# A change to a kernel

A Trainium2 kernel in Tile for eight cores. Each change is traced through the code before it is run; then its result is given, and at the end why.

## The inputs

From the reference program:

~~~python
kernel_name = 'mk_prb_d1_jaxref_r4_5be171'
~~~

The reference program's inputs, by name, type and shape, before any split over the cores:

~~~text
L0_attn_x: bfloat16 [8, 512, 256]
L0_attn_WQ: bfloat16 [256, 256]
L0_attn_WK: bfloat16 [256, 256]
L0_attn_WV: bfloat16 [256, 256]
L0_attn_WO: bfloat16 [256, 256]
L0_ffn_Wq: bfloat16 [16, 256, 64]
L0_ffn_Wk: bfloat16 [16, 256, 64]
L0_ffn_Wv: bfloat16 [16, 8, 256, 64]
L0_ffn_Wo: bfloat16 [16, 8, 64, 256]
L0_ffn_Wsel_v: bfloat16 [16, 8, 256]
L0_ffn_Wsel_o: bfloat16 [16, 8, 256]
L0_ffn_ln1_g: bfloat16 [256]
L0_ffn_ln1_b: bfloat16 [256]
L0_ffn_ln2_g: bfloat16 [256]
L0_ffn_ln2_b: bfloat16 [256]
L0_ffn_W1: bfloat16 [256, 1024]
L0_ffn_b1: bfloat16 [1024]
L0_ffn_W2: bfloat16 [1024, 256]
L0_ffn_b2: bfloat16 [256]
~~~

## The kernel

This version passes the check below.

~~~python
import numpy as np
import concourse.bass as bass
import concourse.tile as tile
from concourse import mybir
from concourse.masks import make_identity
FP32 = mybir.dt.float32
BF16 = mybir.dt.bfloat16
ACT = mybir.ActivationFunctionType
ALU = mybir.AluOpType
AX = mybir.AxisListType
SHIFT = 16.0
def input_shard_spec():
    return {"L0_attn_x": (("core_a", "core_b", "hbm"), None, None)}
def _rope_tables():
    half = 16
    inv = 10000.0 ** (-np.arange(half, dtype=np.float64) / half)
    ang = np.arange(512, dtype=np.float64)[None, :] * inv[:, None]
    cos = np.tile(np.cos(ang), (8, 1)).astype(np.float32)
    sin = np.tile(np.sin(ang), (8, 1)).astype(np.float32)
    return cos, sin
def kernel(tc, ins, outs):
    nc = tc.nc
    out = outs[0]
    x_d = ins["L0_attn_x"]
    cos_np, sin_np = _rope_tables()
    cos_d = nc.inline_tensor(cos_np, name="rope_cos")
    sin_d = nc.inline_tensor(sin_np, name="rope_sin")
    from contextlib import ExitStack
    with ExitStack() as es:
        def sb(name, bufs=1):
            return es.enter_context(tc.sbuf_pool(name=name, bufs=bufs))
        const = sb("const")
        wts = sb("wts")
        act = sb("act")
        wvp = sb("wvp", 6)
        wop = sb("wop", 3)
        gbp = sb("gbp", 4)
        work = sb("work", 2)
        ypool = sb("ypool", 2)
        vpool = sb("vpool", 5)
        ppool = sb("ppool", 2)
        small = sb("small", 4)
        dram = es.enter_context(tc.tile_pool(name="dram", bufs=1, space=bass.MemoryType.DRAM))
        early_es = ExitStack()
        early = early_es.enter_context(tc.sbuf_pool(name="early", bufs=1))
        early2 = early_es.enter_context(tc.sbuf_pool(name="early2", bufs=2))
        psA = es.enter_context(tc.psum_pool(name="psA", bufs=1))
        ps2 = es.enter_context(tc.psum_pool(name="ps2", bufs=2))
        def ld(out_, in_):
            return nc.sync.dma_start(out=out_, in_=in_)
        ident = const.tile([128, 128], BF16, name="ident")
        make_identity(nc, ident[:])
        ones = const.tile([128, 64], BF16, name="ones")
        nc.gpsimd.memset(ones[:], 1.0)
        tie = const.tile([128, 16, 8], FP32, name="tie")
        for e in range(8):
            nc.gpsimd.memset(tie[:, :, e], -1e-6 * e)
        epsb = const.tile([128, 1], FP32, name="epsb")
        nc.gpsimd.memset(epsb[:], 1e-5)
        shb = const.tile([128, 1], FP32, name="shb")
        nc.gpsimd.memset(shb[:], -SHIFT)
        nc.scalar.preload_act_table_set("natural_log_exp_and_others")
        xs = act.tile([128, 4, 256], BF16, name="xs")
        ld(xs[:], x_d[0].rearrange("(t p) d -> p t d", p=128))
        wsel = wts.tile([128, 2, 256], BF16, name="wsel")
        ld(wsel[:, 0, :], ins["L0_ffn_Wsel_v"].rearrange("h e d -> (h e) d"))
        ld(wsel[:, 1, :], ins["L0_ffn_Wsel_o"].rearrange("h e d -> (h e) d"))
        wk = early.tile([128, 16, 2, 64], BF16, name="wk")
        wq = early.tile([128, 16, 2, 64], BF16, name="wq")
        wqr = early.tile([128, 2, 4, 256], BF16, name="wqr")
        wkr = early.tile([128, 2, 4, 256], BF16, name="wkr")
        def load_qk_w(w_, n_):
            ld(w_[:].rearrange("a h j p -> a h (j p)"),
               ins[n_].rearrange("h (a j) p -> a h (j p)", j=2))
        def perm_qk_w(copy, wr, w_):
            for part in range(2):
                copy(wr[:, :, part, :].rearrange("a j (h i) -> a j h i", h=16),
                     w_[:, :, :, 16 * part:16 * part + 16].rearrange("a h j i -> a j h i"))
            copy(wr[:, :, 2:4, :].rearrange("a j c m -> a j (c m)").rearrange("a j (h i) -> a j h i", h=16),
                 w_[:, :, :, 32:64].rearrange("a h j i -> a j h i"))
        cos = const.tile([128, 512], BF16, name="cos")
        sin = const.tile([128, 512], BF16, name="sin")
        nc.gpsimd.dma_start(out=cos[:], in_=cos_d[:])
        nc.gpsimd.dma_start(out=sin[:], in_=sin_d[:])
        wv_t = {}
        def load_wv(h):
            t = wvp.tile([128, 8, 128], BF16, name="wv")
            ld(t[:], ins["L0_ffn_Wv"][h].rearrange("e (a j) p -> a e (j p)", j=2))
            wv_t[h] = t
        load_qk_w(wk, "L0_ffn_Wk")
        load_wv(0)
        load_wv(1)
        load_qk_w(wq, "L0_ffn_Wq")
        w1q = wts.tile([128, 2, 256], BF16, name="w1q")
        w1k = wts.tile([128, 2, 256], BF16, name="w1k")
        w1v = wts.tile([128, 2, 256], BF16, name="w1v")
        for w_, n_ in ((w1q, "L0_attn_WQ"), (w1k, "L0_attn_WK"), (w1v, "L0_attn_WV")):
            ld(w_[:], ins[n_].rearrange("(a j) c -> a j c", j=2))
        w1o = wts.tile([128, 4, 256], BF16, name="w1o")
        nc.gpsimd.memset(w1o[:], 0.0)
        wo_src = ins["L0_attn_WO"].rearrange("(g i r) c -> i r g c", g=4, i=4, r=16)
        for i in range(4):
            ld(w1o[32 * i:32 * i + 16, :, :], wo_src[i])
        w1qp = wts.tile([128, 2, 16, 32], BF16, name="w1qp")
        w1kp = wts.tile([128, 2, 16, 32], BF16, name="w1kp")
        for wp, w_ in ((w1qp, w1q), (w1kp, w1k)):
            nc.gpsimd.memset(wp[:], 0.0)
        load_wv(2)
        load_wv(3)
        V1 = act.tile([128, 4, 16, 32], BF16, name="V1")
        nc.gpsimd.memset(V1[:], 0.0)
        man = tc.manual_schedule(engines={mybir.EngineType.PE, mybir.EngineType.Activation, mybir.EngineType.DVE,
                                          mybir.EngineType.Pool})
        man.__enter__()
        def ln_stats(src_ap):
            st = small.tile([128, 6], FP32, name="bst")
            nc.vector.bn_stats(out=st[:], in_=src_ap)
            mv = small.tile([128, 2], FP32, name="bmv")
            nc.vector.bn_aggr(out=mv[:], in_=st[:])
            lg = small.tile([128, 1], FP32, name="blg")
            nc.scalar.activation(out=lg[:], in_=mv[:, 1:2], func=ACT.Ln, bias=epsb[:])
            rs = small.tile([128, 1], FP32, name="brs")
            nc.scalar.activation(out=rs[:], in_=lg[:], func=ACT.Exp, scale=-0.5)
            return mv, rs
        xn = act.tile([128, 4, 256], FP32, name="xn")
        xT = act.tile([128, 2, 512], BF16, name="xT")
        xTl = act.tile([128, 2, 512], BF16, name="xTl")
        wselT = wts.tile([128, 2, 256], BF16, name="wselT")
        pw = ps2.tile([128, 2, 256], BF16, name="Y")
        for g in range(2):
            for j in range(2):
                nc.tensor.transpose(pw[:, j, 128 * g:128 * g + 128], wsel[:, g, j::2], ident[:])
        nc.vector.tensor_copy(wselT[:], pw[:])
        for t in range(4):
            mv, rs = ln_stats(xs[:, t, :])
            nc.vector.tensor_scalar(out=xn[:, t, :], in0=xs[:, t, :], scalar1=mv[:, 0:1], scalar2=rs[:],
                                    op0=ALU.subtract, op1=ALU.mult)
            xhi = work.tile([128, 256], BF16, name="xhi")
            xlo = work.tile([128, 256], BF16, name="xlo")
            nc.vector.tensor_copy(xhi[:], xn[:, t, :])
            nc.vector.tensor_sub(xlo[:], xn[:, t, :], xhi[:])
            pt = ps2.tile([128, 2, 2, 128], BF16, name="S")
            for k, src in ((0, xhi), (1, xlo)):
                for j in range(2):
                    nc.tensor.transpose(pt[:, k, j, :], src[:, j::2], ident[:])
            nc.vector.tensor_copy(xT[:, :, 128 * t:128 * t + 128], pt[:, 0])
            nc.scalar.copy(xTl[:, :, 128 * t:128 * t + 128], pt[:, 1])
        gv = act.tile([128, 4, 128], FP32, name="gv")
        go = act.tile([128, 4, 128], BF16, name="go")
        logit = [act.tile([128, 4, 16, 8], FP32, name=f"logit{g}") for g in range(2)]
        def gate(g, dst):
            l4 = logit[g][:].rearrange("p t h e -> p (t h) e")
            lf = logit[g][:].rearrange("p t h e -> p (t h e)")
            m1 = early.tile([128, 64, 1], FP32, name="gm1")
            nc.vector.reduce_max(m1[:], l4, axis=AX.X)
            k1 = early.tile([128, 64, 8], FP32, name="gk1")
            nc.vector.tensor_tensor(k1[:], l4, m1[:].to_broadcast([128, 64, 8]), op=ALU.is_ge)
            nc.vector.scalar_tensor_tensor(k1[:], k1[:], -1e30, l4, op0=ALU.mult, op1=ALU.add)
            m2 = early.tile([128, 64, 1], FP32, name="gm2")
            nc.vector.reduce_max(m2[:], k1[:], axis=AX.X)
            k2 = early.tile([128, 64, 8], FP32, name="gk2")
            nc.vector.tensor_tensor(k2[:], l4, m2[:].to_broadcast([128, 64, 8]), op=ALU.is_ge)
            ex = early.tile([128, 512], FP32, name="gex")
            nc.scalar.activation(out=ex[:], in_=lf, func=ACT.Exp, scale=-1.0)
            nc.gpsimd.tensor_scalar(out=ex[:], in0=ex[:], scalar1=1e18, scalar2=None, op0=ALU.min)
            nc.scalar.activation(out=ex[:], in_=ex[:], func=ACT.Ln, bias=1.0)
            nc.scalar.activation(out=ex[:], in_=ex[:], func=ACT.Exp, scale=-1.0)
            nc.vector.tensor_mul(dst[:].rearrange("p t e -> p (t e)"), ex[:], k2[:].rearrange("p h e -> p (h e)"))
        for t in range(4):
            pl = ps2.tile([128, 2, 16, 8], FP32, name="S")
            ts = slice(128 * t, 128 * t + 128)
            n = 0
            for src in (xT, xTl):
                for j in range(2):
                    nc.tensor.matmul(pl[:].rearrange("p a h e -> p (a h e)"), src[:, j, ts], wselT[:, j, :],
                                     start=(n == 0), stop=(n == 3))
                    n += 1
            nc.vector.tensor_add(logit[0][:, t], pl[:, 0], tie[:])
            nc.vector.tensor_add(logit[1][:, t], pl[:, 1], tie[:])
        gate(0, gv)
        goT = act.tile([128, 512], BF16, name="goT")
        goT_d = dram.tile([128, 512], BF16, name="goT_d")
        def go_transpose():
            pg = ps2.tile([128, 512], BF16, name="S")
            for t in range(4):
                nc.tensor.transpose(pg[:, 128 * t:128 * t + 128], go[:, t, :], ident[:])
            nc.scalar.copy(goT[:], pg[:])
            ld(goT_d[:], goT[:])
        vts = {}
        ygs = {}
        def v_half(c, t, hh):
            if t == 0 and hh == 0:
                vts[c] = vpool.tile([128, 4, 2, 64], BF16, name="vt")
            vt = vts[c]
            ts = slice(128 * t, 128 * t + 128)
            if hh == 0:
                ygs[c] = ypool.tile([128, 2, 512], BF16, name="yg")
            yg = ygs[c]
            h = 2 * c + hh
            y = ps2.tile([128, 512], FP32, name="Y")
            for j in range(2):
                nc.tensor.matmul(y[:], xT[:, j, ts], wv_t[h][:, :, 64 * j:64 * j + 64],
                                 start=(j == 0), stop=(j == 1))
            nc.vector.tensor_tensor(
                yg[:, hh, :].rearrange("p (e q) -> p e q", e=8), y[:].rearrange("p (e q) -> p e q", e=8),
                gv[:, t, 8 * h:8 * h + 8].unsqueeze(2).to_broadcast([128, 8, 64]), op=ALU.mult)
            if hh == 1:
                a1 = ypool.tile([128, 2, 256], BF16, name="a1")
                nc.vector.tensor_add(a1[:], yg[:, :, 0:256], yg[:, :, 256:512])
                a2 = ypool.tile([128, 2, 128], BF16, name="a2")
                nc.vector.tensor_add(a2[:], a1[:, :, 0:128], a1[:, :, 128:256])
                nc.vector.tensor_add(vt[:, t], a2[:, :, 0:64], a2[:, :, 64:128])
        def v_unit(c, t):
            v_half(c, t, 0)
            v_half(c, t, 1)
        qk_d = [dram.tile([16, 64, 512], BF16, name=f"qk_d{i}") for i in range(2)]
        kq = act.tile([128, 16, 512], BF16, name="kq")
        kT = kq[:, 0:8, :]
        qT = kq[:, 8:16, :]
        flip = [0]
        def proj_bank():
            flip[0] = (flip[0] + 1) % 4
            if flip[0] < 2:
                return ps2.tile([128, 512], FP32, name="S")
            return psA.tile([128, 512], FP32, name="PV" if flip[0] == 2 else "SM")
        def proj(lhs, rhs, dst):
            pp = proj_bank()
            for j in range(2):
                nc.tensor.matmul(pp[:], lhs(j), rhs(j), start=(j == 0), stop=(j == 1))
            nc.scalar.copy(dst, pp[:])
        def rot(w_, a, part):
            e = early2.tile([128, 512], BF16, name=f"ro{part}")
            proj(lambda j: w_[:, j, part, 128 * a:128 * a + 128], lambda j: xT[:, j, :], e[:])
            return e
        def rope(qi, a, A, B):
            for eng, out_, ca, cb, op, r0 in ((nc.vector, "ra", cos, sin, "sub", 0), (nc.gpsimd, "rb", sin, cos, "add", 16)):
                r = early2.tile([128, 512], BF16, name=out_)
                t2 = early2.tile([128, 512], BF16, name="t" + out_)
                eng.tensor_mul(r[:], A[:], ca[:])
                eng.tensor_mul(t2[:], B[:], cb[:])
                (eng.tensor_sub if op == "sub" else eng.tensor_add)(r[:], r[:], t2[:])
                ld(qk_d[qi][8 * a:8 * a + 8, r0:r0 + 16, :], r[:])
        def pas(qi, w_, a2):
            e = early2.tile([128, 512], BF16, name="pas")
            proj(lambda j: w_[:, j, 2 + a2 // 2, 128 * (a2 % 2):128 * (a2 % 2) + 128], lambda j: xT[:, j, :], e[:])
            ld(qk_d[qi][4 * a2:4 * a2 + 4, 32:64, :], e[:])
        perm_qk_w(nc.scalar.copy, wkr, wk)
        perm_qk_w(nc.gpsimd.tensor_copy, wqr, wq)
        for wp, w_ in ((w1qp, w1q), (w1kp, w1k)):
            nc.gpsimd.tensor_copy(wp[:, :, :, 0:16], w_[:].rearrange("a j (h r) -> a j h r", h=16))
        vq = [(c, t) for c in range(3) for t in range(4)]
        def next_v():
            if vq:
                v_unit(*vq.pop(0))
        for a in range(2):
            for qi, w_, dstT in ((1, wkr, kT), (0, wqr, qT)):
                dv = qk_d[qi][:].rearrange("(c h) p s -> (h p) c s", h=2)
                A = rot(w_, a, 0)
                B = rot(w_, a, 1)
                next_v()
                pas(qi, w_, 2 * a)
                pas(qi, w_, 2 * a + 1)
                rope(qi, a, A, B)
                next_v()
                ld(dstT[:, 4 * a:4 * a + 4, :], dv[:, 4 * a:4 * a + 4, :])
        load_wv(4)
        load_wv(5)
        QT1 = act.tile([128, 4, 512], BF16, name="QT1")
        KT1 = act.tile([128, 4, 512], BF16, name="KT1")
        o1T = act.tile([128, 4, 512], BF16, name="o1T")
        gate(1, go)
        for g in range(4):
            for dst, wp in ((KT1, w1kp), (QT1, w1qp)):
                proj(lambda j: wp[:, j, 4 * g:4 * g + 4, :], lambda j: xT[:, j, :], dst[:, g, :])
            if g == 1:
                next_v()
        for t in range(4):
            pp = proj_bank()
            for j in range(2):
                nc.tensor.matmul(pp[:, 0:256], xT[:, j, 128 * t:128 * t + 128], w1v[:, j, :],
                                 start=(j == 0), stop=(j == 1))
            nc.scalar.copy(V1[:, t, :, 0:16], pp[:, 0:256].rearrange("p (h r) -> p h r", h=16))
        go_transpose()
        early_es.close()
        late = es.enter_context(tc.sbuf_pool(name="late", bufs=1, reuse_waits="tile"))
        ogpool = es.enter_context(tc.sbuf_pool(name="ogpool", bufs=4, reuse_waits="tile"))
        def softmax_norm(pv, sm, dst):
            L = work.tile([128, 512], FP32, name="L")
            nc.scalar.activation(out=L[:], in_=sm[:], func=ACT.Ln)
            nc.scalar.activation(out=L[:], in_=L[:], func=ACT.Exp, scale=-1.0)
            nc.vector.tensor_mul(dst, pv[:], L[:])
        Ps = {}
        def s_unit(c, t):
            if t == 0:
                Ps[c] = ppool.tile([128, 2, 4, 512], BF16, name="P", tag="P")
            P = Ps[c]
            ss = []
            for hh in range(2):
                s_ = ps2.tile([128, 512], FP32, name="S")
                nc.tensor.matmul(s_[:], kT[64 * hh:64 * hh + 64, c, 128 * t:128 * t + 128],
                                 qT[64 * hh:64 * hh + 64, c, :], start=True, stop=True)
                ss.append(s_)
            for hh in range(2):
                nc.scalar.activation(out=P[:, hh, t, :], in_=ss[hh][:], func=ACT.Exp, scale=0.125, bias=shb[:])
        oTs = {}
        def pv_unit(c):
            P, vt = Ps[c], vts[c]
            pv = psA.tile([128, 512], FP32, name="PV")
            sm = psA.tile([128, 512], FP32, name="SM")
            for t in range(4):
                for hh in range(2):
                    nc.tensor.matmul(sm[64 * hh:64 * hh + 64, :], ones[:], P[:, hh, t, :],
                                     start=(t == 0), stop=(t == 3))
            for t in range(4):
                for hh in range(2):
                    nc.tensor.matmul(pv[64 * hh:64 * hh + 64, :], vt[:, t, hh, :], P[:, hh, t, :],
                                     start=(t == 0), stop=(t == 3))
            oT = work.tile([128, 512], BF16, name="oT")
            softmax_norm(pv, sm, oT[:])
            oTs[c] = oT
        ogs = {}
        def og_unit(c, eh, es_):
            if (c, eh) not in ogs:
                ogs[c, eh] = ogpool.tile([128, 4, 512], BF16, name="og")
            og = ogs[c, eh]
            for e in es_:
                eng = nc.gpsimd if e >= (2 if c < 7 else 3) else nc.vector
                eng.tensor_mul(og[:, e, :], oTs[c][:], wos[c][1][eh][:, e, :])
        accs = []
        def o_unit(c, eh, ts_=range(4)):
            og, wo = ogs[c, eh], wos[c][0]
            if not accs:
                accs.extend(psA.tile([128, 2, 256], FP32, name=f"acc{i}") for i in range(2))
            for t in ts_:
                for e in range(4):
                    nc.tensor.matmul(accs[t // 2][:, t % 2, :], og[:, e, 128 * t:128 * t + 128],
                                     wo[:, 4 * eh + e, :],
                                     start=(c == 0 and eh == 0 and e == 0 and t % 2 == 0),
                                     stop=(c == 7 and eh == 1 and e == 3), skip_group_check=True)
        wos = {}
        def load_wo(c):
            wo = wop.tile([128, 8, 256], BF16, name="wo")
            for hh in range(2):
                ld(wo[64 * hh:64 * hh + 64], ins["L0_ffn_Wo"][2 * c + hh].rearrange("e p d -> p e d"))
            gbs = []
            for eh in range(2):
                gb = gbp.tile([128, 4, 512], BF16, name="gb")
                for hh in range(2):
                    h = 2 * c + hh
                    ld(gb[64 * hh:64 * hh + 64].rearrange("p e s -> p (e s)"),
                       goT_d[8 * h + 4 * eh:8 * h + 4 * eh + 4, :].rearrange("e s -> (e s)").unsqueeze(0)
                       .to_broadcast([64, 2048]))
                gbs.append(gb)
            wos[c] = (wo, gbs)
        P1s = {}
        def mha_s(g, t):
            n0 = 128 * t
            P1 = late.tile([128, 4, 512 - n0], BF16, name=f"P1{t}")
            P1s[g, t] = P1
            for i0 in (0, 2):
                ss = []
                for i in (i0, i0 + 1):
                    s_ = ps2.tile([128, 512], FP32, name="S")
                    nc.tensor.matmul(s_[:, n0:], KT1[32 * i:32 * i + 32, g, n0:n0 + 128],
                                     QT1[32 * i:32 * i + 32, g, n0:], start=True, stop=True)
                    ss.append(s_)
                for i in (i0, i0 + 1):
                    nc.scalar.activation(out=P1[:, i, :], in_=ss[i - i0][:, n0:], func=ACT.Exp, scale=0.25)
            nc.gpsimd.affine_select(out=P1[:, :, 0:128], in_=P1[:, :, 0:128],
                                    pattern=[[0, 4], [1, 128]], compare_op=ALU.is_ge, fill=0.0, base=0,
                                    channel_multiplier=-1)
        def mha_pv(g):
            pv = psA.tile([128, 512], FP32, name="PV")
            sm = psA.tile([128, 512], FP32, name="SM")
            for t in range(4):
                n0 = 128 * t
                for dst in (sm, pv):
                    for i in range(4):
                        lhs = ones[:, 0:32] if dst is sm else V1[:, t, 4 * g + i, :]
                        nc.tensor.matmul(dst[32 * i:32 * i + 32, n0:], lhs, P1s[g, t][:, i, :],
                                         start=(t == 0), stop=(t == 3), skip_group_check=True,
                                         tile_position=(0, 32 * i))
            softmax_norm(pv, sm, o1T[:, g, :])
        resb = act.tile([128, 4, 256], FP32, name="resb")
        lnb = {}
        for n_ in ("ln1_g", "ln1_b", "ln2_g", "ln2_b", "b2"):
            lnb[n_] = const.tile([128, 256], BF16, name=f"bc_{n_}")
        brow = const.tile([12, 128], BF16, name="brow")
        bcol = const.tile([128, 12], FP32, name="bcol")
        w1 = late.tile([128, 2, 1024], BF16, name="w1")
        w2 = late.tile([128, 8, 256], BF16, name="w2")
        def load_late():
            for n_, tb in lnb.items():
                ld(tb[:], ins["L0_ffn_" + n_][:].unsqueeze(0).to_broadcast([128, 256]))
            ld(w1[:], ins["L0_ffn_W1"].rearrange("(a j) f -> a j f", j=2))
            ld(w2[:], ins["L0_ffn_W2"].rearrange("(k a) d -> a k d", a=128))
            ld(brow[0:8, :], ins["L0_ffn_b1"].rearrange("(k a) -> k a", a=128))
            for n_, r0 in (("ln1_g", 8), ("ln1_b", 10)):
                src = ins["L0_ffn_" + n_].rearrange("(a j) -> j a", j=2)
                for j in range(2):
                    with nc.allow_non_contiguous_dma("tiny"):
                        ld(brow[r0 + j:r0 + j + 1, :], src[j:j + 1, :])
        def mha_out(t):
            pp = ps2.tile([128, 512], FP32, name="Y")
            for g in range(4):
                nc.tensor.matmul(pp[:, 0:256], o1T[:, g, 128 * t:128 * t + 128], w1o[:, g, :],
                                 start=(g == 0), stop=(g == 3))
            nc.vector.tensor_add(resb[:, t, :], pp[:, 0:256], xs[:, t, :])
            nc.gpsimd.tensor_add(resb[:, t, :], resb[:, t, :], lnb["ln2_b"][:])
        load_wo(0)
        for t in range(4):
            s_unit(0, t)
            next_v()
        load_wv(6)
        load_wv(7)
        load_late()
        mq = []
        for g in range(4):
            mq += [(mha_s, (g, t)) for t in range(4)] + [(mha_pv, (g,))]
        mq += [(mha_out, (t,)) for t in range(4)]
        def next_m():
            if mq:
                f, a_ = mq.pop(0)
                f(*a_)
        for c in range(8):
            if 0 < c and c + 3 < 8:
                load_wv(2 * c + 6)
                load_wv(2 * c + 7)
            if c < 7:
                load_wo(c + 1)
            pv_unit(c)
            for t in range(4):
                if c < 5:
                    v_half(c + 3, t, 0)
                if c > 0:
                    o_unit(c - 1, t // 2, [2 * (t % 2)])
                next_m()
                if c < 5:
                    v_half(c + 3, t, 1)
                if c > 0:
                    o_unit(c - 1, t // 2, [2 * (t % 2) + 1])
                if c < 7:
                    s_unit(c + 1, t)
                og_unit(c, t // 2, (2, 0) if t % 2 == 0 else (3, 1))
        pb = ps2.tile([128, 12], BF16, name="S")
        nc.tensor.transpose(pb[:], brow[:], ident[0:12, 0:12])
        nc.vector.tensor_copy(bcol[:], pb[:])
        srcb = act.tile([128, 4, 256], FP32, name="srcb")
        zT = act.tile([128, 2, 512], BF16, name="zT")
        hT = ppool.tile([128, 8, 512], BF16, name="hT", tag="P")
        yo = act.tile([128, 4, 256], BF16, name="yo")
        def ln1_unit(t):
            u = work.tile([128, 256], FP32, name="u")
            nc.vector.tensor_add(u[:], accs[t // 2][:, t % 2, :], xn[:, t, :])
            mv, rs = ln_stats(u[:])
            z = work.tile([128, 256], FP32, name="z")
            zb = work.tile([128, 256], BF16, name="zb")
            nc.vector.tensor_scalar(out=zb[:], in0=u[:], scalar1=mv[:, 0:1], scalar2=rs[:],
                                    op0=ALU.subtract, op1=ALU.mult)
            pt = ps2.tile([128, 2, 128], BF16, name="S")
            for j in range(2):
                nc.tensor.transpose(pt[:, j, :], zb[:, j::2], ident[:])
            for j in range(2):
                nc.scalar.activation(out=zT[:, j, 128 * t:128 * t + 128], in_=pt[:, j, :], func=ACT.Identity,
                                     scale=bcol[:, 8 + j:9 + j], bias=bcol[:, 10 + j:11 + j])
            nc.gpsimd.tensor_scalar(out=z[:], in0=u[:], scalar1=mv[:, 0:1], scalar2=rs[:],
                                    op0=ALU.subtract, op1=ALU.mult)
            nc.gpsimd.tensor_mul(z[:], z[:], lnb["ln1_g"][:])
            nc.gpsimd.tensor_add(z[:], z[:], lnb["ln1_b"][:])
            nc.gpsimd.tensor_add(srcb[:, t, :], z[:], lnb["b2"][:])
        def w1_unit(k, half):
            pp = ps2.tile([128, 512], FP32, name="Y")
            hs = slice(256 * half, 256 * half + 256)
            for j in range(2):
                nc.tensor.matmul(pp[:, 0:256], w1[:, j, 128 * k:128 * k + 128], zT[:, j, hs],
                                 start=(j == 0), stop=(j == 1))
            if k % 2 == 0:
                nc.scalar.activation(out=hT[:, k, hs], in_=pp[:, 0:256], func=ACT.Relu, bias=bcol[:, k:k + 1])
            else:
                nc.vector.tensor_scalar(out=hT[:, k, hs], in0=pp[:, 0:256], scalar1=bcol[:, k:k + 1], scalar2=0.0,
                                        op0=ALU.add, op1=ALU.max)
        def w2_unit(t):
            pp = ps2.tile([128, 512], FP32, name="S")
            for k in range(8):
                nc.tensor.matmul(pp[:, 0:256], hT[:, k, 128 * t:128 * t + 128], w2[:, k, :],
                                 start=(k == 0), stop=(k == 7))
            u = work.tile([128, 256], FP32, name="u")
            nc.vector.tensor_add(u[:], pp[:, 0:256], srcb[:, t, :])
            mv, rs = ln_stats(u[:])
            w = work.tile([128, 256], FP32, name="z")
            nc.vector.scalar_tensor_tensor(w[:], u[:], mv[:, 0:1], lnb["ln2_g"][:], op0=ALU.subtract, op1=ALU.mult)
            nc.vector.scalar_tensor_tensor(yo[:, t, :], w[:], rs[:], resb[:, t, :], op0=ALU.mult, op1=ALU.add)
        o_unit(7, 0)
        o_unit(7, 1, [0, 1])
        ln1_unit(0)
        ln1_unit(1)
        o_unit(7, 1, [2, 3])
        ln1_unit(2)
        ln1_unit(3)
        for half in range(2):
            for k in range(8):
                w1_unit(k, half)
            for t in (2 * half, 2 * half + 1):
                w2_unit(t)
        man.__exit__(None, None, None)
        every = kq[:].rearrange("p (r k) s -> p r (k s)", k=2)
        with tc.collective(replica_groups=[list(range(8))], shared_outs=[every], sems=1) as cc:
            (recv,) = cc.sems
            inc = cc.remote_dma_broadcast_einops(every, yo[:].rearrange("p t d -> p (t d)"), remote_sem=recv,
                                                 repeat="R p f -> S p R f")
            cc.wait_inc(recv, inc, acquire=[every])
        ev = every.rearrange("p r (t d) -> p r t d", t=4)
        for r in range(8):
            ld(out[r].rearrange("(t p) d -> p t d", p=128), ev[:, r])
~~~

## The check

Each version is built for the chip and then run in the instruction-level simulator with its race detector on. The run must end, and the outputs must be finite and agree with the reference within bounds. A version can fail by a data race, a semaphore race, a deadlock, NaN or inf, wrong values, a read of memory that it has not written, or a refusal by the build. The simulator fills memory that was never written with NaN and refuses most reads of bytes that still belong to an earlier tile. Tile gives a tile its slot at its first write; tiles of one tag take their slots in the order in which the code first writes them, while other ready work may be reordered; a deadlock over slots is found when the kernel is built.

## Change 1, to the kernel above

~~~diff
--- before.py
+++ after.py
@@ -112,15 +112,16 @@
         man = tc.manual_schedule(engines={mybir.EngineType.PE, mybir.EngineType.Activation, mybir.EngineType.DVE,
                                           mybir.EngineType.Pool})
         man.__enter__()
-        def ln_stats(src_ap):
-            st = small.tile([128, 6], FP32, name="bst")
-            nc.vector.bn_stats(out=st[:], in_=src_ap)
-            mv = small.tile([128, 2], FP32, name="bmv")
-            nc.vector.bn_aggr(out=mv[:], in_=st[:])
-            lg = small.tile([128, 1], FP32, name="blg")
-            nc.scalar.activation(out=lg[:], in_=mv[:, 1:2], func=ACT.Ln, bias=epsb[:])
-            rs = small.tile([128, 1], FP32, name="brs")
-            nc.scalar.activation(out=rs[:], in_=lg[:], func=ACT.Exp, scale=-0.5)
+        def ln_stats(src_aps):
+            n = len(src_aps)
+            mv = small.tile([128, n, 2], FP32, name="bmv")
+            for i, ap in enumerate(src_aps):
+                st = small.tile([128, 6], FP32, name="bst")
+                nc.vector.bn_stats(out=st[:], in_=ap)
+                nc.vector.bn_aggr(out=mv[:, i, :], in_=st[:])
+            rs = small.tile([128, n], FP32, name="brs")
+            nc.scalar.activation(out=rs[:], in_=mv[:, :, 1], func=ACT.Ln, bias=epsb[:])
+            nc.scalar.activation(out=rs[:], in_=rs[:], func=ACT.Exp, scale=-0.5)
             return mv, rs
         xn = act.tile([128, 4, 256], FP32, name="xn")
         xT = act.tile([128, 2, 512], BF16, name="xT")
@@ -130,29 +131,43 @@
         for g in range(2):
             for j in range(2):
                 nc.tensor.transpose(pw[:, j, 128 * g:128 * g + 128], wsel[:, g, j::2], ident[:])
-        nc.vector.tensor_copy(wselT[:], pw[:])
+        mv0, rs0 = ln_stats([xs[:, t, :] for t in range(4)])
+        xhis = []
+        xlos = []
         for t in range(4):
-            mv, rs = ln_stats(xs[:, t, :])
-            nc.vector.tensor_scalar(out=xn[:, t, :], in0=xs[:, t, :], scalar1=mv[:, 0:1], scalar2=rs[:],
+            nc.vector.tensor_scalar(out=xn[:, t, :], in0=xs[:, t, :], scalar1=mv0[:, t, 0:1], scalar2=rs0[:, t:t + 1],
                                     op0=ALU.subtract, op1=ALU.mult)
-            xhi = work.tile([128, 256], BF16, name="xhi")
-            xlo = work.tile([128, 256], BF16, name="xlo")
-            nc.vector.tensor_copy(xhi[:], xn[:, t, :])
-            nc.vector.tensor_sub(xlo[:], xn[:, t, :], xhi[:])
-            pt = ps2.tile([128, 2, 2, 128], BF16, name="S")
-            for k, src in ((0, xhi), (1, xlo)):
-                for j in range(2):
-                    nc.tensor.transpose(pt[:, k, j, :], src[:, j::2], ident[:])
-            nc.vector.tensor_copy(xT[:, :, 128 * t:128 * t + 128], pt[:, 0])
-            nc.scalar.copy(xTl[:, :, 128 * t:128 * t + 128], pt[:, 1])
+            xhi = early2.tile([128, 256], BF16, name="xhi")
+            nc.scalar.copy(xhi[:], xn[:, t, :])
+            xhis.append(xhi)
+            if t > 0:
+                xlo = early2.tile([128, 256], BF16, name="xlo")
+                nc.vector.tensor_sub(xlo[:], xn[:, t - 1, :], xhis[t - 1][:])
+                xlos.append(xlo)
+            if t == 3:
+                xlo = early2.tile([128, 256], BF16, name="xlo")
+                nc.vector.tensor_sub(xlo[:], xn[:, t, :], xhis[t][:])
+                xlos.append(xlo)
+            if t == 1:
+                nc.vector.tensor_copy(wselT[:], pw[:])
+            for tt in ([t - 1] if t > 0 else []) + ([3] if t == 3 else []):
+                pt = ps2.tile([128, 2, 2, 128], BF16, name="S")
+                for k, src in ((0, xhis[tt]), (1, xlos[tt])):
+                    for j in range(2):
+                        nc.tensor.transpose(pt[:, k, j, :], src[:, j::2], ident[:])
+                nc.vector.tensor_copy(xT[:, :, 128 * tt:128 * tt + 128], pt[:, 0])
+                nc.scalar.copy(xTl[:, :, 128 * tt:128 * tt + 128], pt[:, 1])
         gv = act.tile([128, 4, 128], FP32, name="gv")
         go = act.tile([128, 4, 128], BF16, name="go")
         logit = [act.tile([128, 4, 16, 8], FP32, name=f"logit{g}") for g in range(2)]
         def gate(g, dst):
             l4 = logit[g][:].rearrange("p t h e -> p (t h) e")
             lf = logit[g][:].rearrange("p t h e -> p (t h e)")
+            ex = early.tile([128, 512], FP32, name="gex")
+            nc.scalar.activation(out=ex[:], in_=lf, func=ACT.Exp, scale=-1.0)
             m1 = early.tile([128, 64, 1], FP32, name="gm1")
             nc.vector.reduce_max(m1[:], l4, axis=AX.X)
+            nc.vector.tensor_scalar(out=ex[:], in0=ex[:], scalar1=1e18, scalar2=None, op0=ALU.min)
             k1 = early.tile([128, 64, 8], FP32, name="gk1")
             nc.vector.tensor_tensor(k1[:], l4, m1[:].to_broadcast([128, 64, 8]), op=ALU.is_ge)
             nc.vector.scalar_tensor_tensor(k1[:], k1[:], -1e30, l4, op0=ALU.mult, op1=ALU.add)
@@ -160,9 +175,6 @@
             nc.vector.reduce_max(m2[:], k1[:], axis=AX.X)
             k2 = early.tile([128, 64, 8], FP32, name="gk2")
             nc.vector.tensor_tensor(k2[:], l4, m2[:].to_broadcast([128, 64, 8]), op=ALU.is_ge)
-            ex = early.tile([128, 512], FP32, name="gex")
-            nc.scalar.activation(out=ex[:], in_=lf, func=ACT.Exp, scale=-1.0)
-            nc.gpsimd.tensor_scalar(out=ex[:], in0=ex[:], scalar1=1e18, scalar2=None, op0=ALU.min)
             nc.scalar.activation(out=ex[:], in_=ex[:], func=ACT.Ln, bias=1.0)
             nc.scalar.activation(out=ex[:], in_=ex[:], func=ACT.Exp, scale=-1.0)
             nc.vector.tensor_mul(dst[:].rearrange("p t e -> p (t e)"), ex[:], k2[:].rearrange("p h e -> p (h e)"))
@@ -176,8 +188,8 @@
                                      start=(n == 0), stop=(n == 3))
                     n += 1
             nc.vector.tensor_add(logit[0][:, t], pl[:, 0], tie[:])
-            nc.vector.tensor_add(logit[1][:, t], pl[:, 1], tie[:])
-        gate(0, gv)
+            nc.scalar.copy(logit[1][:, t], pl[:, 1])
+            nc.gpsimd.tensor_add(logit[1][:, t], logit[1][:, t], tie[:])
         goT = act.tile([128, 512], BF16, name="goT")
         goT_d = dram.tile([128, 512], BF16, name="goT_d")
         def go_transpose():
@@ -248,6 +260,7 @@
         perm_qk_w(nc.gpsimd.tensor_copy, wqr, wq)
         for wp, w_ in ((w1qp, w1q), (w1kp, w1k)):
             nc.gpsimd.tensor_copy(wp[:, :, :, 0:16], w_[:].rearrange("a j (h r) -> a j h r", h=16))
+        gate(0, gv)
         vq = [(c, t) for c in range(3) for t in range(4)]
         def next_v():
             if vq:
@@ -257,11 +270,13 @@
                 dv = qk_d[qi][:].rearrange("(c h) p s -> (h p) c s", h=2)
                 A = rot(w_, a, 0)
                 B = rot(w_, a, 1)
-                next_v()
+                if (a, qi) != (0, 1):
+                    next_v()
                 pas(qi, w_, 2 * a)
                 pas(qi, w_, 2 * a + 1)
+                if (a, qi) != (0, 1):
+                    next_v()
                 rope(qi, a, A, B)
-                next_v()
                 ld(dstT[:, 4 * a:4 * a + 4, :], dv[:, 4 * a:4 * a + 4, :])
         load_wv(4)
         load_wv(5)
@@ -307,14 +322,15 @@
             P, vt = Ps[c], vts[c]
             pv = psA.tile([128, 512], FP32, name="PV")
             sm = psA.tile([128, 512], FP32, name="SM")
-            for t in range(4):
-                for hh in range(2):
-                    nc.tensor.matmul(sm[64 * hh:64 * hh + 64, :], ones[:], P[:, hh, t, :],
-                                     start=(t == 0), stop=(t == 3))
-            for t in range(4):
-                for hh in range(2):
-                    nc.tensor.matmul(pv[64 * hh:64 * hh + 64, :], vt[:, t, hh, :], P[:, hh, t, :],
-                                     start=(t == 0), stop=(t == 3))
+            for ts_ in ((0, 1, 2), (3,)):
+                for t in ts_:
+                    for hh in range(2):
+                        nc.tensor.matmul(sm[64 * hh:64 * hh + 64, :], ones[:], P[:, hh, t, :],
+                                         start=(t == 0), stop=(t == 3))
+                for t in ts_:
+                    for hh in range(2):
+                        nc.tensor.matmul(pv[64 * hh:64 * hh + 64, :], vt[:, t, hh, :], P[:, hh, t, :],
+                                         start=(t == 0), stop=(t == 3))
             oT = work.tile([128, 512], BF16, name="oT")
             softmax_norm(pv, sm, oT[:])
             oTs[c] = oT
@@ -353,22 +369,25 @@
                 gbs.append(gb)
             wos[c] = (wo, gbs)
         P1s = {}
-        def mha_s(g, t):
+        def mha_s(g, t, part=0):
             n0 = 128 * t
-            P1 = late.tile([128, 4, 512 - n0], BF16, name=f"P1{t}")
-            P1s[g, t] = P1
-            for i0 in (0, 2):
-                ss = []
-                for i in (i0, i0 + 1):
-                    s_ = ps2.tile([128, 512], FP32, name="S")
-                    nc.tensor.matmul(s_[:, n0:], KT1[32 * i:32 * i + 32, g, n0:n0 + 128],
-                                     QT1[32 * i:32 * i + 32, g, n0:], start=True, stop=True)
-                    ss.append(s_)
-                for i in (i0, i0 + 1):
-                    nc.scalar.activation(out=P1[:, i, :], in_=ss[i - i0][:, n0:], func=ACT.Exp, scale=0.25)
-            nc.gpsimd.affine_select(out=P1[:, :, 0:128], in_=P1[:, :, 0:128],
-                                    pattern=[[0, 4], [1, 128]], compare_op=ALU.is_ge, fill=0.0, base=0,
-                                    channel_multiplier=-1)
+            n = 512 - n0
+            if part == 0:
+                P1s[g, t] = late.tile([128, 4, n], BF16, name=f"P1{t}")
+            P1 = P1s[g, t]
+            heads = [2 * part, 2 * part + 1] if t < 2 else [0, 1, 2, 3]
+            ss = []
+            for i in heads:
+                s_ = ps2.tile([128, 512], FP32, name="S" if len(ss) < 2 else "Y")
+                nc.tensor.matmul(s_[:, 0:n], KT1[32 * i:32 * i + 32, g, n0:n0 + 128],
+                                 QT1[32 * i:32 * i + 32, g, n0:], start=True, stop=True)
+                ss.append(s_)
+            for i, s_ in zip(heads, ss):
+                nc.scalar.activation(out=P1[:, i, :], in_=s_[:, 0:n], func=ACT.Exp, scale=0.25)
+            if part == 1 or t >= 2:
+                nc.gpsimd.affine_select(out=P1[:, :, 0:128], in_=P1[:, :, 0:128],
+                                        pattern=[[0, 4], [1, 128]], compare_op=ALU.is_ge, fill=0.0, base=0,
+                                        channel_multiplier=-1)
         def mha_pv(g):
             pv = psA.tile([128, 512], FP32, name="PV")
             sm = psA.tile([128, 512], FP32, name="SM")
@@ -416,7 +435,7 @@
         load_late()
         mq = []
         for g in range(4):
-            mq += [(mha_s, (g, t)) for t in range(4)] + [(mha_pv, (g,))]
+            mq += [(mha_s, a_) for a_ in ((g, 0, 0), (g, 0, 1), (g, 1, 0), (g, 1, 1), (g, 2), (g, 3))] + [(mha_pv, (g,))]
         mq += [(mha_out, (t,)) for t in range(4)]
         def next_m():
             if mq:
@@ -445,31 +464,42 @@
         pb = ps2.tile([128, 12], BF16, name="S")
         nc.tensor.transpose(pb[:], brow[:], ident[0:12, 0:12])
         nc.vector.tensor_copy(bcol[:], pb[:])
+        b12 = const.tile([128, 256], FP32, name="b12")
+        nc.gpsimd.tensor_add(b12[:], lnb["ln1_b"][:], lnb["b2"][:])
         srcb = act.tile([128, 4, 256], FP32, name="srcb")
         zT = act.tile([128, 2, 512], BF16, name="zT")
         hT = ppool.tile([128, 8, 512], BF16, name="hT", tag="P")
         yo = act.tile([128, 4, 256], BF16, name="yo")
-        def ln1_unit(t):
-            u = work.tile([128, 256], FP32, name="u")
-            nc.vector.tensor_add(u[:], accs[t // 2][:, t % 2, :], xn[:, t, :])
-            mv, rs = ln_stats(u[:])
-            z = work.tile([128, 256], FP32, name="z")
-            zb = work.tile([128, 256], BF16, name="zb")
-            nc.vector.tensor_scalar(out=zb[:], in0=u[:], scalar1=mv[:, 0:1], scalar2=rs[:],
-                                    op0=ALU.subtract, op1=ALU.mult)
-            pt = ps2.tile([128, 2, 128], BF16, name="S")
-            for j in range(2):
-                nc.tensor.transpose(pt[:, j, :], zb[:, j::2], ident[:])
-            for j in range(2):
-                nc.scalar.activation(out=zT[:, j, 128 * t:128 * t + 128], in_=pt[:, j, :], func=ACT.Identity,
-                                     scale=bcol[:, 8 + j:9 + j], bias=bcol[:, 10 + j:11 + j])
-            nc.gpsimd.tensor_scalar(out=z[:], in0=u[:], scalar1=mv[:, 0:1], scalar2=rs[:],
-                                    op0=ALU.subtract, op1=ALU.mult)
-            nc.gpsimd.tensor_mul(z[:], z[:], lnb["ln1_g"][:])
-            nc.gpsimd.tensor_add(z[:], z[:], lnb["ln1_b"][:])
-            nc.gpsimd.tensor_add(srcb[:, t, :], z[:], lnb["b2"][:])
+        def ln1_pair(half):
+            tt = (2 * half, 2 * half + 1)
+            us = []
+            for t in tt:
+                u = work.tile([128, 256], FP32, name="u")
+                nc.vector.tensor_add(u[:], accs[half][:, t % 2, :], xn[:, t, :])
+                us.append(u)
+            mv, rs = ln_stats([u[:] for u in us])
+            zbs = []
+            for i, t in enumerate(tt):
+                zb = work.tile([128, 256], BF16, name="zb")
+                nc.vector.tensor_scalar(out=zb[:], in0=us[i][:], scalar1=mv[:, i, 0:1], scalar2=rs[:, i:i + 1],
+                                        op0=ALU.subtract, op1=ALU.mult)
+                zbs.append(zb)
+            for i, t in enumerate(tt):
+                pt = ps2.tile([128, 2, 128], BF16, name="S")
+                for j in range(2):
+                    nc.tensor.transpose(pt[:, j, :], zbs[i][:, j::2], ident[:])
+                for j in range(2):
+                    nc.scalar.activation(out=zT[:, j, 128 * t:128 * t + 128], in_=pt[:, j, :], func=ACT.Identity,
+                                         scale=bcol[:, 8 + j:9 + j], bias=bcol[:, 10 + j:11 + j])
+            for i, t in enumerate(tt):
+                z = work.tile([128, 256], FP32, name="z")
+                nc.gpsimd.tensor_scalar(out=z[:], in0=us[i][:], scalar1=mv[:, i, 0:1], scalar2=rs[:, i:i + 1],
+                                        op0=ALU.subtract, op1=ALU.mult)
+                nc.gpsimd.tensor_mul(z[:], z[:], lnb["ln1_g"][:])
+                nc.gpsimd.tensor_add(srcb[:, t, :], z[:], b12[:])
         def w1_unit(k, half):
-            pp = ps2.tile([128, 512], FP32, name="Y")
+            pp = (ps2.tile([128, 512], FP32, name="Y") if k % 4 < 2 else
+                  psA.tile([128, 512], FP32, name="PV" if k % 4 == 2 else "SM"))
             hs = slice(256 * half, 256 * half + 256)
             for j in range(2):
                 nc.tensor.matmul(pp[:, 0:256], w1[:, j, 128 * k:128 * k + 128], zT[:, j, hs],
@@ -479,29 +509,36 @@
             else:
                 nc.vector.tensor_scalar(out=hT[:, k, hs], in0=pp[:, 0:256], scalar1=bcol[:, k:k + 1], scalar2=0.0,
                                         op0=ALU.add, op1=ALU.max)
-        def w2_unit(t):
-            pp = ps2.tile([128, 512], FP32, name="S")
-            for k in range(8):
-                nc.tensor.matmul(pp[:, 0:256], hT[:, k, 128 * t:128 * t + 128], w2[:, k, :],
-                                 start=(k == 0), stop=(k == 7))
-            u = work.tile([128, 256], FP32, name="u")
-            nc.vector.tensor_add(u[:], pp[:, 0:256], srcb[:, t, :])
-            mv, rs = ln_stats(u[:])
-            w = work.tile([128, 256], FP32, name="z")
-            nc.vector.scalar_tensor_tensor(w[:], u[:], mv[:, 0:1], lnb["ln2_g"][:], op0=ALU.subtract, op1=ALU.mult)
-            nc.vector.scalar_tensor_tensor(yo[:, t, :], w[:], rs[:], resb[:, t, :], op0=ALU.mult, op1=ALU.add)
+        def w2_pair(half):
+            tt = (2 * half, 2 * half + 1)
+            us = []
+            for t in tt:
+                pp = ps2.tile([128, 512], FP32, name="S")
+                for k in range(8):
+                    nc.tensor.matmul(pp[:, 0:256], hT[:, k, 128 * t:128 * t + 128], w2[:, k, :],
+                                     start=(k == 0), stop=(k == 7))
+                u = work.tile([128, 256], FP32, name="u")
+                nc.vector.tensor_add(u[:], pp[:, 0:256], srcb[:, t, :])
+                us.append(u)
+            mv, rs = ln_stats([u[:] for u in us])
+            ws_ = []
+            for i, t in enumerate(tt):
+                w = work.tile([128, 256], FP32, name="z")
+                nc.vector.scalar_tensor_tensor(w[:], us[i][:], mv[:, i, 0:1], lnb["ln2_g"][:], op0=ALU.subtract, op1=ALU.mult)
+                ws_.append(w)
+            for i, t in enumerate(tt):
+                nc.vector.scalar_tensor_tensor(yo[:, t, :], ws_[i][:], rs[:, i:i + 1], resb[:, t, :], op0=ALU.mult, op1=ALU.add)
         o_unit(7, 0)
         o_unit(7, 1, [0, 1])
-        ln1_unit(0)
-        ln1_unit(1)
+        ln1_pair(0)
         o_unit(7, 1, [2, 3])
-        ln1_unit(2)
-        ln1_unit(3)
-        for half in range(2):
-            for k in range(8):
-                w1_unit(k, half)
-            for t in (2 * half, 2 * half + 1):
-                w2_unit(t)
+        for k in range(8):
+            w1_unit(k, 0)
+        ln1_pair(1)
+        w2_pair(0)
+        for k in range(8):
+            w1_unit(k, 1)
+        w2_pair(1)
         man.__exit__(None, None, None)
         every = kq[:].rearrange("p (r k) s -> p r (k s)", k=2)
         with tc.collective(replica_groups=[list(range(8))], shared_outs=[every], sems=1) as cc:
~~~

### Trace

1. The diff, hunk by hunk.
 - `ln_stats` takes a list. `bmv` becomes [128,n,2], `brs` becomes [128,n], `blg` goes, and Ln/Exp run once.
 - Opening layer norm: batched statistics. `xhi`/`xlo` move from `work` to `early2` (2 slots each), `xhi` is now cast on ScalarE, transposes lag one trip, and the `wselT` copy moves to t=1.
 - `gate`: `ex` is allocated first, and its min moves from Pool to DVE.
 - `logit[1]`: a ScalarE copy from PSUM, then a Pool add.
 - `gate(0, gv)` moves behind the weight permutations.
 - Projection loop: both `next_v()` calls are conditional, and the second now precedes `rope`.
 - `pv_unit`: sm/pv matmuls are split into t 0..2 and t 3.
 - `mha_s`: takes a `part`, uses tags S and Y, and writes columns 0:n. `mq` is rebuilt.
 - Tail: `b12` (1 KiB in `const`), `ln1_pair`, `w1_unit` over Y, Y, PV, SM, `w2_pair`, and a new order.

2. `ln_stats`. With n=4, `mv[:, i, :]` is [128,2] for each `bn_aggr`, and `mv[:, :, 1]` and `rs` are both [128,4]. The second activation runs in place over the same elements. `st` has four slots and each is released by its own `bn_aggr`. Scalars `mv0[:, t, 0:1]` and `rs0[:, t:t + 1]` are [128,1] fp32, so the pair shares a dtype, as the Trainium skill's page on VectorE requires. Legal.

3. Can two `early2` slots carry four `xhi`? At t=2, `xhi[2]` needs the slot of `xhi[0]`, whose last readers are the sub and the transposes for tt=0, both emitted at t=1. At t=3, `xhi[3]` needs `xhi[1]`, last read at t=2. For `xlo`, at t=3 `xlo[2]` takes the slot of `xlo[0]` (read at t=1) and `xlo[3]` that of `xlo[1]` (read at t=2). Every release is emitted before the write that waits for it. The list of tt is [], [0], [1], [2,3], so all four column blocks of `xT` and `xTl` are written. `wselT` is written at t=1, before the logit matmuls. No cycle here.

4. `gate` and logits. ScalarE writes `ex` from `lf`, DVE clamps it, ScalarE does Ln and Exp, and DVE multiplies; each queue holds these in that order. `pl[:, 0]` and `pl[:, 1]` sit in one bank and are read by DVE and ScalarE. Reads of one bank by two engines do collide, by the Trainium skill's PSUM page, but both are accesses to one Tile tile, and Tile serializes a same-bank pair of two engines within a tensor. The Pool add touches only SBUF: `logit[1]` and `tie`. `gv` is written by the moved gate before the first `next_v()`, which is the first reader.

5. The projection loop removes calls, so the call count must be checked against the queue. `vq = [(c, t) for c in range(3) for t in range(4)]` holds 12 entries, and each `next_v()` pops one.
 - Trips are (a,qi) = (0,1), (0,0), (1,1), (1,0).
 - The condition `(a, qi) != (0, 1)` gives 0 calls on the first trip and 2 on each of the other three: 6.
 - `if g == 1: next_v()` gives 1, for 7.
 - The loop `s_unit(0, t)` / `next_v()` gives 4, for 11.
 - The main loop calls no `next_v`; it calls `v_half(c + 3, ...)`, for chunks 3 to 7.
 
 Before the change the count was 8+1+4 = 13, one spare over 12. Now it is 11, one short.

6. Which entry stays? Pops go in order: the six in the loop take (0,0)..(0,3), (1,0), (1,1); g==1 takes (1,2); the last four take (1,3), (2,0), (2,1), (2,2). Entry (2,3) stays in `vq` for good. `vts[2]` was created at `v_half(2, 0, 0)`, so Python finds the tile, but `nc.vector.tensor_add(vt[:, t], ...)` never runs for c=2, t=3.

7. Who reads those bytes? At c=2, `pv_unit(2)` takes `vt = vts[c]`, and its second block `(3,)` issues the matmul with `vt[:, t, hh, :]` at t=3 for hh 0 and 1. That is `vt[:, 3]`, 256 bytes per partition. `vpool` has 5 slots, and chunk 2 is the third tile of its tag, so its slot had no earlier owner whose data could stand in. No other line writes `vt` under any name. The bytes were never written. They are NaN and enter PV, `oTs[2]`, the gated `og` products and then `accs`, with no mask on the way. The fault holds on every schedule.

8. Does something fail at the build earlier? Weight slots: `wvp` has 6; `load_wv(10)` at c=2 reuses the slot of wv 4, whose last emitted reader is now v_unit(2,2). That is earlier in the code, so no wait goes unmet.

9. `mha_s`. For t<2 the heads are 0,1 then 2,3; for t>=2 all four, two S banks and two Y banks. The older Y owners are evacuated by DVE or ScalarE instructions emitted earlier. Widths n = 512, 384, 256, 128 match `P1`. The select runs once, after the last heads. `mq` holds 4×7+4 = 32, and `next_m` is called 8×4 = 32 times, so the last `mha_out(3)` runs at c=7, t=3. This count is exact.

10. `pv_unit`: sm and pv are separate banks and the two hh halves lie in different quadrants, so `first_mm` at t=0 of one clears nothing of the other. Splitting at t=3 keeps `start` and `stop` on the same trips. Numerically neutral.

11. Tail. `u` has two slots: `ln1_pair(1)` waits for the Pool reads of pair 0, emitted before; `w2_pair(0)` waits for pair 1 likewise. `z` slots pass from Pool tiles to DVE tiles in code order. `accs[1]` is complete after `o_unit(7, 1, [2, 3])`, before `ln1_pair(1)`. `hT` and `zT` halves are written before use. PV and SM come free after the last softmax, and PSUM stays at 4+4 banks. `b12` reads two loaded rows on Pool, in SBUF.

12. Space: `work` loses 2 KiB, `early2` gains 2 KiB, `const` gains 1 KiB. The printed tiles sum to about 198 KiB in the early phase against roughly 208 KiB usable, so there is room.

13. Weighing. Slots, banks and operands close, and no deadlock or build refusal appears. The certain fault is the undrained queue: 11 pops for 12 units, so `vt[:, 3]` of chunk 2 is read by `pv_unit(2)` without a writer. The forecast is a read of memory never written; its visible sign may be NaN (E), which would be the consequence of that read.

Verdict before the run: it reads memory that it has not written, or goes out of bounds (chance of passing: 3 in 100).

### Result

The version read memory that it had not written, or went out of bounds.

~~~text
concourse.bass_interp.WorkerFailure: Worker process crashed during simulation: 1 (exit code 1), 2 (exit code 1), 3 (exit code 1), 4 (exit code 1), 5 (exit code 1), 6 (exit code 1), 7 (exit code 1), 8 (exit code 1)
Worker 1 raised RuntimeError: Attempt to read data for sbuf tensor vt_714 (id: 141) accessed memory that's uninitialized
(The other workers' errors are in this exception's `raised`, and on stderr.)
~~~

## Trying a fix

Steps 5 to 7 found this fault. The message's sbuf tensor `vt_714` is most likely the chunk 2 `vt` of step 7, read by `pv_unit(2)` at t=3. The repair must supply a twelfth `next_v()` before that read; g=3 keeps the lightened first projection trip.

~~~diff
--- before.py
+++ after.py
@@ -288,5 +288,5 @@
             for dst, wp in ((KT1, w1kp), (QT1, w1qp)):
                 proj(lambda j: wp[:, j, 4 * g:4 * g + 4, :], lambda j: xT[:, j, :], dst[:, g, :])
-            if g == 1:
+            if g in (1, 3):
                 next_v()
         for t in range(4):
~~~

The pops become 6+2+4 = 12, so (2,3) is drained at `s_unit(0, 3)`, before `pv_unit(2)`. At g=3 the pop is (1,3), whose `wv_t[2]` and `wv_t[3]` are already loaded; it takes Y banks and `yg` slots whose last readers come earlier in the code. No byte is added. The remaining risk is a fault in the regrouped `mha_s` or tail that this read hid, though the trace closes both. Chance of passing: 90 in 100.

The patched version passed the check.

The run confirms that a twelfth pop closes the refused read; the patched version was not run on a chip. The patch cures the fault, since the missing unit is now computed. It gives up nothing of the change: the first projection trip stays without V units. By the same count, one more `next_v()` directly after the `s_unit(0, t)` loop would also supply the twelfth pop; that version was not run. The regrouped `mha_s` and tail passed only as part of the whole.

## Why change 1 failed

The rule that decides is the checker's: a matmul may not read bytes of a tile that nothing has written. Before the change, the projection loop's unconditional calls left one spare pop, which `if vq:` swallowed; the same guard cannot report a unit left in the queue.

By the code a chip would be harmed too (not run): the matmul would take whatever bytes the slot held, and a quarter of chunk 2's V rows would be wrong.

The trace in hindsight. Step 5 decided it with its recount, and steps 6 and 7 followed the unit left over to its reader. The recounts of steps 5, 7 and 9 hold. The result settles step 13's doubt about the visible sign: the simulator refused the read itself, so the NaN that step 7 sends into PV never got there in the run. The patched version's pass bears out the slot and bank readings of steps 3, 8, 9 and 11 as far as the check goes, since those lines stand unchanged in it. The trace named no second fault, and none showed.

To carry over. When a change makes calls that drain a fixed work queue conditional, recount all pops against the queue's length, and where an `if vq:` guard hides a mismatch, find the reader of the unit left over.
